# A change to a kernel

A Trainium2 kernel in raw Bass. Each change is traced through the code before it is run; then its result is given, and at the end why.

## The inputs

From the reference program:

~~~python
kernel_name = 'mk_adj_resnorm_d1_adj_r2_4248be'
_drawn_inputs = setup_inputs
def setup_inputs(seed: int=0):
    np.random.seed(seed)
    _w = jnp.asarray
    def _rec_inputs():
        import jax
        import jax.numpy as jnp
        _gk = jax.random.key(seed)
        x = 7.22e-05 + 1 * jax.random.normal(jax.random.fold_in(_gk, 1), (32, 256, 256), jnp.float32)
        _a = jax.random.bernoulli(jax.random.fold_in(_gk, 2), 0.0078125, (32, 256, 256))
        _a = jnp.logical_or(_a, jnp.swapaxes(_a, -1, -2))
        _a = jnp.logical_or(_a, jnp.eye(256, dtype=bool))
        _af = _a.astype(jnp.float32)
        _af = _af * jax.random.uniform(jax.random.fold_in(_gk, 3), (32, 256, 256), jnp.float32, 0.05, 1)
        adj = _af
        return (x, adj)
    x, adj = _rec_inputs()
    def _L0_gnn_setup():
        import jax, jax.numpy as jnp
        import numpy as np
        EPS_LN = 1e-05
        def hypergraph_conv(x, adj, W, b):
            N, C, _ = adj.shape
            H = (adj != 0).astype(x.dtype)
            w = adj.reshape(N, -1)[:, :C]
            xw = jnp.einsum('ncd,hd->nch', x, W)
            Dn = jnp.einsum('nce,ne->nc', H, w)
            Dn = jnp.where(Dn > 0, 1.0 / Dn, 0.0)
            Be = H.sum(axis=1)
            Be = jnp.where(Be > 0, 1.0 / Be, 0.0)
            m = Be[:, :, None] * jnp.einsum('nce,nch->neh', H, xw)
            out = Dn[:, :, None] * jnp.einsum('nce,neh->nch', H, m)
            return out + b
        def layer_norm(x, g, b):
            mu = jnp.mean(x, axis=-1, keepdims=True)
            var = jnp.var(x, axis=-1, keepdims=True)
            return (x - mu) * jax.lax.rsqrt(var + EPS_LN) * g + b
        key = jax.random.key(seed)
        ks = jax.random.split(key, 4)
        N, C, Din, Dh, Dout = (16, 512, 256, 512, 256)
        x = jax.random.normal(ks[0], (N, C, Din), dtype=jnp.float32)
        adj = jax.random.uniform(ks[1], (N, C, C), dtype=jnp.float32, minval=0.1, maxval=1.0)
        W1 = jax.random.normal(ks[2], (Dh, Din), dtype=jnp.float32) * (1.0 / np.sqrt(Din))
        b1 = jnp.zeros((Dh,), dtype=jnp.float32)
        gamma = jnp.ones((Dh,), dtype=jnp.float32)
        beta = jnp.zeros((Dh,), dtype=jnp.float32)
        W2 = jax.random.normal(ks[3], (Dout, Dh), dtype=jnp.float32) * (1.0 / np.sqrt(Dh))
        b2 = jnp.zeros((Dout,), dtype=jnp.float32)
        return {'x': x, 'adj': adj, 'W1': W1, 'b1': b1, 'gamma': gamma, 'beta': beta, 'W2': W2, 'b2': b2}
    _L0_gnn_all = _L0_gnn_setup()
    _L0_gnn_in = {k: v for k, v in _L0_gnn_all.items() if k in ('W1', 'b1', 'gamma', 'beta', 'W2', 'b2')}
    del _L0_gnn_all
    return {'x': x, 'adj': adj, 'L0_gnn_W1': _L0_gnn_in['W1'], 'L0_gnn_b1': _L0_gnn_in['b1'], 'L0_gnn_gamma': _L0_gnn_in['gamma'], 'L0_gnn_beta': _L0_gnn_in['beta'], 'L0_gnn_W2': _L0_gnn_in['W2'], 'L0_gnn_b2': _L0_gnn_in['b2']}
def setup_inputs(seed=0):
    import zlib
    import numpy as np
    out = dict(_drawn_inputs(seed))
    spreads = {'L0_gnn_b1': (0.0, 0.1),
     'L0_gnn_gamma': (1.0, 0.2),
     'L0_gnn_beta': (0.0, 0.1),
     'L0_gnn_b2': (0.0, 0.1)}
    factors = {}
    for name, (base, spread) in spreads.items():
        noise = np.random.default_rng([zlib.crc32(name.encode()), seed]).standard_normal(out[name].shape)
        drawn = base * np.exp(spread * noise) if base else spread * noise
        out[name] = jnp.asarray(drawn.astype(out[name].dtype))
    for name, factor in factors.items():
        out[name] = (out[name] * factor).astype(out[name].dtype)
    return out
~~~

## The kernel

This version passes the check below.

~~~python
from contextlib import ExitStack
import concourse.bass as bass
from concourse import mybir
ALU = mybir.AluOpType
ACT = mybir.ActivationFunctionType
F32 = mybir.dt.float32
F32R = mybir.dt.float32r
BF16 = mybir.dt.bfloat16
AX_X = mybir.AxisListType.X
P = 128
EPS = 1e-5
SUMS = 32
TINY = 1.1754944e-38
def hypergraph_resnorm_kernel(nc, x, adj, W1, b1, gamma, beta, W2, b2, out):
    N, C, DI = x.shape
    DH = W1.shape[0]
    DO = W2.shape[0]
    CT, ET, DT, HT_, OT = C // P, C // P, DI // P, DH // P, DO // P
    assert C == 2 * P and DI == DO == 2 * P and DH == 4 * P and N % 2 == 0 and N >= 12
    x_rows = x.rearrange("n (p t) d -> n p t d", t=CT)
    adj_rows = adj.rearrange("n (p t) e -> n p t e", t=CT)
    out_rows = out.rearrange("n (p t) d -> n p t d", t=CT)
    with ExitStack() as ctx:
        def sb(name, shape, dt=F32):
            return ctx.enter_context(nc.sbuf_tensor(name, shape, dt))
        def bank(name, shape):
            return ctx.enter_context(nc.psum_tensor(name, shape, F32))
        def sem(name):
            return ctx.enter_context(nc.semaphore(name))
        ident = sb("ident", [P, P])
        ident_b = sb("ident_b", [P, P], BF16)
        ones = sb("ones", [P, P])
        eps = sb("eps", [P, 1])
        w1_in = sb("w1_in", [P, HT_, DI])
        w2_in = sb("w2_in", [P, OT, DH])
        gamma_all = sb("gamma_all", [P, DH])
        beta_all = sb("beta_all", [P, DH])
        wrow_in = sb("wrow_in", [N, C])
        b1_all = sb("b1_all", [P, DH])
        b2_all = sb("b2_all", [P, DO])
        edge_w = sb("edge_w", [P, ET, N, 2], F32R)
        w1_hi = sb("w1_hi", [P, DT, DH], F32R)
        w1_lo = sb("w1_lo", [P, DT, DH], F32R)
        w2_g = sb("w2_g", [P, OT, DH])
        w2_part = sb("w2_part", [P, OT, DH // SUMS])
        w2_sum = sb("w2_sum", [P, OT])
        w2_shift = sb("w2_shift", [P, OT])
        w2_c = sb("w2_c", [P, OT, DH])
        w2_b = sb("w2_b", [P, OT, DH])
        beta_col = sb("beta_col", [P, OT])
        beta_rep = sb("beta_rep", [P, OT, P])
        w2_hi = sb("w2_hi", [P, HT_, DO], F32R)
        w2_lo = sb("w2_lo", [P, HT_, DO], F32R)
        beta_w2 = sb("beta_w2", [P, DO])
        x_in = [sb(f"x_in{j}", [P, CT, DI]) for j in range(2)]
        adj_in = [sb(f"adj_in{j}", [P, CT, C]) for j in range(2)]
        res = [sb(f"res{j}", [P, CT, DO]) for j in range(2)]
        t_sb = [sb(f"t_sb{j}", [P, CT, DO]) for j in range(2)]
        out_sb = [sb(f"out_sb{j}", [P, CT, DO]) for j in range(2)]
        a_hi = [sb(f"a_hi{j}", [P, CT, C], F32R) for j in range(2)]
        a_lo = [sb(f"a_lo{j}", [P, CT, C], F32R) for j in range(2)]
        node_inv = [sb(f"node_inv{j}", [P, CT]) for j in range(2)]
        h = sb("h", [P, CT, C], BF16)
        ht = sb("ht", [P, ET, C], F32R)
        edge_n = sb("edge_n", [P, ET])
        edge_n1 = sb("edge_n1", [P, ET])
        edge_inv = sb("edge_inv", [P, ET])
        edge_inv_hi = sb("edge_inv_hi", [P, ET], F32R)
        edge_inv_lo = sb("edge_inv_lo", [P, ET])
        hb_hi = sb("hb_hi", [P, ET, C + 2], F32R)
        hb_lo = sb("hb_lo", [P, ET, C], F32R)
        node_w = sb("node_w", [P, CT])
        node_w1 = sb("node_w1", [P, CT])
        node_r = sb("node_r", [P, CT])
        x_hi = sb("x_hi", [P, CT, DI], F32R)
        x_lo = sb("x_lo", [P, CT, DI], F32R)
        x2 = sb("x2", [P, CT, DO])
        p_hi = sb("p_hi", [P, DT, C], F32R)
        p_lo = sb("p_lo", [P, DT, C], F32R)
        v = sb("v", [P, CT, DH])
        r = sb("r", [P, CT, DH])
        st = sb("st", [P, 2 * CT, 6])
        mv = sb("mv", [P, 2 * CT, 2])
        sd = sb("sd", [P, 2 * CT])
        sd_inv = sb("sd_inv", [P, 2 * CT])
        newton_a = sb("newton_a", [P, 2 * CT])
        newton_b = sb("newton_b", [P, 2 * CT])
        rstd = sb("rstd", [P, 2 * CT])
        shift = sb("shift", [P, CT])
        spare = sb("spare", [P, 3])
        r_hi = sb("r_hi", [P, HT_, C], F32R)
        r_lo = sb("r_lo", [P, HT_, C], F32R)
        y = sb("y", [P, CT, DO])
        y_hi = sb("y_hi", [P, CT, DO], F32R)
        y_lo = sb("y_lo", [P, CT, DO], F32R)
        zr = [bank(f"zr{k}", [P, 512]) for k in range(2)]
        ys = [bank(f"ys{t}", [P, 512]) for t in range(2)]
        aps = bank("aps", [P, CT, 512])
        qs = bank("qs", [P, 512])
        ts = ctx.enter_context(nc.psum_tensor("ts", [P, 1024], BF16))
        z_ps = zr
        r_ps = [b[:, :].rearrange("p (k c) -> p k c", k=2) for b in zr]
        y_ps = [b[:, 0:DO] for b in ys]
        a_ps = aps[:, :, 0:C]
        d_ps = aps[:, :, C:C + 2]
        p_ps = aps[:, 0, :].rearrange("p (k c) -> p k c", k=DT)
        q_ps = qs[:, :].rearrange("p (t o) -> p t o", t=CT)
        t_ps = ts[:, 0:ET * C].rearrange("p (k c) -> p k c", k=ET)
        w1_ps = zr
        w2_ps = [b[:, :].rearrange("p (k o) -> p k o", k=2) for b in ys]
        wcol_ps = qs[:, DO:DO + ET * N].rearrange("p (k n) -> p k n", k=ET)
        beta_ps = qs[:, 0:DO]
        s_wrow = sem("s_edge_weights_loaded")
        s_w1 = sem("s_w1_loaded")
        s_w2 = sem("s_w2_loaded")
        s_gamma = sem("s_gamma_loaded")
        s_beta = sem("s_beta_loaded")
        s_b1 = sem("s_b1_loaded")
        s_b2 = sem("s_b2_loaded")
        s_zeroed = sem("s_zeroed")
        s_ones = sem("s_ones_made")
        s_const = sem("s_const_made")
        s_root = sem("s_root_taken")
        s_ewT = sem("s_edge_w_transposed")
        s_ewh = sem("s_edge_w_hi")
        s_ewl = sem("s_edge_w_lo")
        s_w1T = sem("s_w1_transposed")
        s_w1h = sem("s_w1_hi")
        s_w1l = sem("s_w1_lo")
        s_w2g = sem("s_w2_gamma")
        s_w2s = sem("s_w2_sums")
        s_w2m = sem("s_w2_means")
        s_w2c = sem("s_w2_centred")
        s_w2T = sem("s_w2_transposed")
        s_w2h = sem("s_w2_hi")
        s_w2l = sem("s_w2_lo")
        s_w2b = sem("s_w2_beta")
        s_bsum = sem("s_beta_sums")
        s_brep = sem("s_beta_rep")
        s_bT = sem("s_beta_w2_spread")
        s_bw2 = sem("s_beta_w2")
        x_loaded = [sem(f"x_loaded{j}") for j in range(2)]
        adj_loaded = [sem(f"adj_loaded{j}") for j in range(2)]
        out_stored = [sem(f"out_stored{j}") for j in range(2)]
        h_done = sem("h_done")
        edge_w_done = sem("edge_w_done")
        T_done = sem("T_done")
        A_tile = sem("A_tile")
        P_done = sem("P_done")
        Z_tile = sem("Z_tile")
        R_half = sem("R_half")
        Y_tile = sem("Y_tile")
        Q_done = sem("Q_done")
        ht_tile = sem("ht_tile")
        edge_n1_done = sem("edge_n1_done")
        edge_inv_done = sem("edge_inv_done")
        edge_hi_done = sem("edge_hi_done")
        edge_lo_done = sem("edge_lo_done")
        hb_hi_done = sem("hb_hi_done")
        hb_lo_done = sem("hb_lo_done")
        a_hi_tile = sem("a_hi_tile")
        a_lo_tile = sem("a_lo_tile")
        node_w_tile = sem("node_w_tile")
        node_w1_done = sem("node_w1_done")
        node_r_done = sem("node_r_done")
        node_inv_done = sem("node_inv_done")
        x_hi_done = sem("x_hi_done")
        x_lo_done = sem("x_lo_done")
        x2_done = sem("x2_done")
        res_done = sem("res_done")
        p_hi_done = sem("p_hi_done")
        p_lo_done = sem("p_lo_done")
        v_tile = sem("v_tile")
        r_tile = sem("r_tile")
        st1_tile = sem("st1_tile")
        r_hi_tile = sem("r_hi_tile")
        r_lo_tile = sem("r_lo_tile")
        y_tile = sem("y_tile")
        y_hi_tile = sem("y_hi_tile")
        y_lo_tile = sem("y_lo_tile")
        t_tile = sem("t_tile")
        st2_tile = sem("st2_tile")
        mv_done = sem("mv_done")
        sd_done = sem("sd_done")
        sd_inv_done = sem("sd_inv_done")
        newton_a_done = sem("newton_a_done")
        newton_b_done = sem("newton_b_done")
        rstd_done = sem("rstd_done")
        shift_done = sem("shift_done")
        out_tile = sem("out_tile")
        def known(m, j):
            return not isinstance(m, int) or 0 <= 2 * m + j < N
        def ones_(m, j):
            return 2 * m + (j + 1)
        def tiles(m, j, t):
            return 4 * m + (2 * j + t + 1)
        def loads(m, j):
            return 16 * m + 16 * (j // 2 + 1)
        def wait(eng, s, value):
            if not isinstance(value, int) or value > 0:
                eng.wait_ge(s, value)
        def run(eng, slot, setup=None, ahead=2):
            slot(-1, 0)
            if setup:
                setup()
            slot(-1, 1)
            for m in range(2):
                slot(m, 0)
                slot(m, 1)
            whole = (N - ahead) // 2
            with eng.Fori(2, whole) as m:
                slot(m, 0)
                slot(m, 1)
            for m in range(whole, N // 2):
                slot(m, 0)
                slot(m, 1)
            slot(N // 2, 0)
            slot(N // 2, 1)
        block = ctx.enter_context(nc.Block())
        @block.sync
        def _(sp):
            def load_x(m, j):
                if known(m, j):
                    sp.dma_start(x_in[j % 2][:, :, :], x_rows[2 * m + j]).then_inc(x_loaded[j % 2], 16)
            def load_adj(m, j):
                if known(m, j):
                    sp.dma_start(adj_in[j % 2][:, :, :], adj_rows[2 * m + j]).then_inc(adj_loaded[j % 2], 16)
            def rows(a):
                return a.rearrange("(a d) -> a d", a=1).broadcast_to([P, a.shape[0]])
            load_adj(0, 0)
            sp.dma_start(wrow_in[:, :], adj[:, 0, :]).then_inc(s_wrow, 16)
            load_x(0, 0)
            sp.dma_start(w1_in[:, :, :], W1.rearrange("(k p) d -> p k d", p=P)).then_inc(s_w1, 16)
            sp.dma_start(w2_in[:, :, :], W2.rearrange("(k p) h -> p k h", p=P)).then_inc(s_w2, 16)
            sp.dma_start(gamma_all[:, :], rows(gamma)).then_inc(s_gamma, 16)
            load_adj(0, 1)
            sp.dma_start(b2_all[:, :], rows(b2)).then_inc(s_b2, 16)
            sp.dma_start(b1_all[:, :], rows(b1)).then_inc(s_b1, 16)
            sp.dma_start(beta_all[:, :], rows(beta)).then_inc(s_beta, 16)
            load_x(0, 1)
            def slot(m, j):
                if known(m, j + 4) and known(m, j + 2):
                    wait(sp, h_done, ones_(m, j + 2))
                    load_adj(m, j + 4)
                if known(m, j + 3) and known(m, j + 1):
                    wait(sp, x_hi_done, ones_(m, j + 1))
                    wait(sp, x_lo_done, ones_(m, j + 1))
                    wait(sp, x2_done, ones_(m, j + 1))
                    load_x(m, j + 3)
                if known(m, j - 2):
                    wait(sp, out_tile, tiles(m, j - 2, 1))
                    sp.dma_start(out_rows[2 * m + (j - 2)], out_sb[j % 2][:, :, :]) \
                      .then_inc(out_stored[j % 2], 16)
            run(sp, slot, ahead=4)
            sp.wait_ge(out_stored[0], 16 * (N // 2))
            sp.wait_ge(out_stored[1], 16 * (N // 2))
        @block.tensor
        def _(pe):
            def transpose_h(m, j):
                wait(pe, h_done, ones_(m, j))
                wait(pe, ht_tile, tiles(m, j - 1, 1))
                for t in range(CT):
                    for k in range(ET):
                        ins = pe.transpose(t_ps[:, k, t * P:(t + 1) * P], h[:, t, k * P:(k + 1) * P],
                                           ident_b[:, :])
                ins.then_inc(T_done, 1)
            def build_a(m, j):
                wait(pe, hb_hi_done, ones_(m, j))
                wait(pe, hb_lo_done, ones_(m, j))
                wait(pe, edge_w_done, ones_(m, j))
                wait(pe, p_lo_done, ones_(m, j - 1))
                wait(pe, node_w_tile, tiles(m, j - 1, 1))
                for t in range(CT):
                    at = slice(t * P, (t + 1) * P)
                    for k in range(ET):
                        pe.matmul(aps[:, t, 0:C + 2], ht[:, k, at], hb_hi[:, k, :], start=(k == 0),
                                  stop=False)
                        ins = pe.matmul(a_ps[:, t, :], ht[:, k, at], hb_lo[:, k, :], start=False,
                                        stop=(k == ET - 1))
                    ins.then_inc(A_tile, 1)
            def aggregate_x(m, j):
                wait(pe, x_hi_done, ones_(m, j))
                wait(pe, x_lo_done, ones_(m, j))
                wait(pe, a_hi_tile, tiles(m, j, 1))
                wait(pe, a_lo_tile, tiles(m, j, 0))
                wait(pe, node_w_tile, tiles(m, j, 0))
                n = j % 2
                for k in range(DT):
                    at = slice(k * P, (k + 1) * P)
                    for t in range(CT):
                        for xx in (x_hi, x_lo):
                            pe.matmul(p_ps[:, k, :], xx[:, t, at], a_hi[n][:, t, :],
                                      start=(t == 0 and xx is x_hi), stop=False)
                    for t in range(CT):
                        if k == 0 and t == 1:
                            wait(pe, a_lo_tile, tiles(m, j, 1))
                        ins = pe.matmul(p_ps[:, k, :], x_hi[:, t, at], a_lo[n][:, t, :], start=False,
                                        stop=(t == CT - 1))
                ins.then_inc(P_done, 1)
            def hidden(m, j):
                wait(pe, p_hi_done, ones_(m, j))
                wait(pe, r_lo_tile, tiles(m, j - 1, 1))
                for t in range(CT):
                    at = slice(t * P, (t + 1) * P)
                    for k in range(DT):
                        for w in (w1_hi, w1_lo):
                            pe.matmul(z_ps[t][:, :], p_hi[:, k, at], w[:, k, :],
                                      start=(k == 0 and w is w1_hi), stop=False)
                    if t == 0:
                        wait(pe, p_lo_done, ones_(m, j))
                    for k in range(DT):
                        ins = pe.matmul(z_ps[t][:, :], p_lo[:, k, at], w1_hi[:, k, :], start=False,
                                        stop=(k == DT - 1))
                    ins.then_inc(Z_tile, 1)
            def transpose_r(m, j):
                wait(pe, v_tile, tiles(m, j, 1))
                for t in range(CT):
                    wait(pe, r_tile, tiles(m, j, t))
                    for k in range(HT_):
                        ins = pe.transpose(r_ps[k // 2][:, k % 2, t * P:(t + 1) * P],
                                           r[:, t, k * P:(k + 1) * P], ident[:, :])
                        if t == CT - 1 and k % 2:
                            ins.then_inc(R_half, 1)
            def project(m, j, t):
                wait(pe, y_tile, tiles(m, j - 1, t))
                at = slice(t * P, (t + 1) * P)
                for k in range(HT_):
                    if t == 0 and k % 2 == 0:
                        wait(pe, r_hi_tile, tiles(m, j, k // 2))
                    for w in (w2_hi, w2_lo):
                        pe.matmul(y_ps[t], r_hi[:, k, at], w[:, k, :],
                                  start=(k == 0 and w is w2_hi), stop=False)
                for k in range(HT_):
                    if t == 0 and k % 2 == 0:
                        wait(pe, r_lo_tile, tiles(m, j, k // 2))
                    ins = pe.matmul(y_ps[t], r_lo[:, k, at], w2_hi[:, k, :], start=False,
                                    stop=(k == HT_ - 1))
                ins.then_inc(Y_tile, 1)
            def aggregate_y(m, j):
                wait(pe, t_tile, tiles(m, j - 1, 1))
                wait(pe, y_hi_tile, tiles(m, j, 1))
                n = j % 2
                for t in range(CT):
                    at = slice(t * P, (t + 1) * P)
                    for k in range(CT):
                        for a in (a_hi, a_lo):
                            pe.matmul(q_ps[:, t, :], a[n][:, k, at], y_hi[:, k, :],
                                      start=(k == 0 and a is a_hi), stop=False)
                    if t == 0:
                        wait(pe, y_lo_tile, tiles(m, j, 1))
                    for k in range(CT):
                        ins = pe.matmul(q_ps[:, t, :], a_hi[n][:, k, at], y_lo[:, k, :], start=False,
                                        stop=(k == CT - 1))
                ins.then_inc(Q_done, 1)
            def setup():
                pe.wait_ge(s_wrow, 16)
                for k in range(ET):
                    ins = pe.transpose(wcol_ps[:, k, :], wrow_in[:, k * P:(k + 1) * P], ident[0:N, 0:N])
                ins.then_inc(s_ewT, 1)
                pe.wait_ge(s_w1, 16)
                for d in range(DT):
                    for k in range(HT_):
                        ins = pe.transpose(w1_ps[d][:, k * P:(k + 1) * P], w1_in[:, k, d * P:(d + 1) * P],
                                           ident[:, :])
                    ins.then_inc(s_w1T, 1)
                pe.wait_ge(s_ewl, 1)
            def setup_w2():
                pe.wait_ge(s_w2c, OT)
                for k in range(HT_):
                    for o in range(OT):
                        ins = pe.transpose(w2_ps[k // 2][:, k % 2, o * P:(o + 1) * P],
                                           w2_c[:, o, k * P:(k + 1) * P], ident[:, :])
                    if k % 2:
                        ins.then_inc(s_w2T, 1)
            def setup_beta():
                pe.wait_ge(s_brep, OT)
                for o in range(OT):
                    ins = pe.transpose(beta_ps[:, o * P:(o + 1) * P], beta_rep[:, o, :], ident[:, :])
                ins.then_inc(s_bT, 1)
            def slot(m, j):
                if known(m, j):
                    if isinstance(m, int) and 2 * m + j == 0:
                        pe.wait_ge(s_w1h, DT)
                        pe.wait_ge(s_w1l, DT)
                    hidden(m, j)
                if isinstance(m, int) and 2 * m + j == 0:
                    setup_w2()
                if known(m, j - 1):
                    if isinstance(m, int) and 2 * m + j == 1:
                        pe.wait_ge(s_bw2, 1)
                    aggregate_y(m, j - 1)
                if known(m, j + 1):
                    build_a(m, j + 1)
                if known(m, j):
                    transpose_r(m, j)
                if known(m, j + 2):
                    transpose_h(m, j + 2)
                if known(m, j + 1):
                    aggregate_x(m, j + 1)
                if isinstance(m, int) and 2 * m + j == 0:
                    setup_beta()
                if isinstance(m, int) and 2 * m + j == 0:
                    pe.wait_ge(s_w2h, 2)
                    pe.wait_ge(s_w2l, 2)
                if known(m, j):
                    project(m, j, 0)
                if known(m, j):
                    project(m, j, 1)
            pe.wait_ge(s_const, 3)
            run(pe, slot, setup)
        @block.vector
        def _(dve):
            def setup():
                dve.wait_ge(s_ewT, 1)
                dve.tensor_copy(edge_w[:, :, :, 0], wcol_ps).then_inc(s_ewh, 1)
                dve.wait_ge(s_ewh, 1)
                dve.tensor_tensor(edge_w[:, :, :, 1], wcol_ps, edge_w[:, :, :, 0].bitcast(F32),
                                  ALU.subtract).then_inc(s_ewl, 1)
                edge_weight(0, 0)
                for d in range(DT):
                    dve.wait_ge(s_w1h, d + 1)
                    dve.tensor_tensor(w1_lo[:, d, :], w1_ps[d][:, :], w1_hi[:, d, :].bitcast(F32),
                                      ALU.subtract).then_inc(s_w1l, 1)
            def setup_w2_sums():
                dve.wait_ge(s_w2g, OT)
                dve.tensor_reduce(w2_part[:, :, :], w2_g[:, :, :].rearrange("p o (a b) -> p o a b", b=SUMS),
                                  AX_X, ALU.add).then_inc(s_w2s, 1)
            def setup_w2_centre():
                dve.wait_ge(s_w2s, 1)
                dve.tensor_reduce(w2_sum[:, :], w2_part[:, :, :], AX_X, ALU.add).then_inc(s_w2s, 1)
                dve.wait_ge(s_w2s, 2)
                dve.tensor_scalar(w2_shift[:, :], w2_sum[:, :], -1.0 / DH, None, ALU.mult).then_inc(s_w2m, 1)
                dve.wait_ge(s_w2m, 1)
                for o in range(OT):
                    dve.tensor_scalar(w2_c[:, o, :], w2_g[:, o, :], w2_shift[:, o:o + 1], None,
                                      ALU.add).then_inc(s_w2c, 1)
            def setup_w2():
                for k in range(2):
                    dve.wait_ge(s_w2h, k + 1)
                    dve.tensor_tensor(w2_lo[:, 2 * k:2 * k + 2, :], w2_ps[k],
                                      w2_hi[:, 2 * k:2 * k + 2, :].bitcast(F32),
                                      ALU.subtract).then_inc(s_w2l, 1)
            def setup_beta_row():
                dve.wait_ge(s_bT, 1)
                dve.tensor_copy(beta_w2[:, :], beta_ps).then_inc(s_bw2, 1)
            def conv1_out(m, j, t):
                if t == 0:
                    wait(dve, node_inv_done, ones_(m, j))
                    wait(dve, R_half, tiles(m, j - 1, 1))
                    if isinstance(m, int) and 2 * m + j == 0:
                        dve.wait_ge(s_b1, 16)
                wait(dve, r_tile, tiles(m, j - 1, t))
                wait(dve, Z_tile, tiles(m, j, t))
                dve.scalar_tensor_tensor(v[:, t, :], z_ps[t][:, :], node_inv[j % 2][:, t:t + 1],
                                         b1_all[:, :], ALU.mult, ALU.add).then_inc(v_tile, 1)
            def stats1(m, j, t):
                wait(dve, r_tile, tiles(m, j, t))
                wait(dve, mv_done, ones_(m, j - 1))
                dve.bn_stats(st[:, t, :], r[:, t, :]).then_inc(st1_tile, 1)
            def stats2(m, j, t):
                wait(dve, t_tile, tiles(m, j, t))
                wait(dve, mv_done, ones_(m, j + 1))
                dve.bn_stats(st[:, CT + t, :], t_sb[j % 2][:, t, :]).then_inc(st2_tile, 1)
            def columns(m, j):
                return (0 if known(m, j) else CT), (2 * CT if known(m, j - 2) else CT)
            def before_means(m, j):
                if known(m, j):
                    wait(dve, st1_tile, tiles(m, j, 1))
                if known(m, j - 2):
                    wait(dve, st2_tile, tiles(m, j - 2, 1))
                wait(dve, sd_done, ones_(m, j - 1))
                wait(dve, newton_a_done, ones_(m, j - 1))
                wait(dve, shift_done, ones_(m, j - 3))
            def means(m, j):
                a, b = columns(m, j)
                for c in range(a, b):
                    ins = dve.bn_aggr(mv[:, c, :], st[:, c, :])
                ins.then_inc(mv_done, 1)
            def invert(m, j):
                a, b = columns(m, j)
                wait(dve, sd_done, ones_(m, j))
                wait(dve, rstd_done, ones_(m, j - 1))
                dve.reciprocal(sd_inv[:, a:b], sd[:, a:b]).then_inc(sd_inv_done, 1)
            def newton1(m, j):
                a, b = columns(m, j)
                wait(dve, sd_inv_done, ones_(m, j))
                wait(dve, newton_b_done, ones_(m, j - 1))
                dve.scalar_tensor_tensor(newton_a[:, a:b], mv[:, a:b, 1], EPS, sd_inv[:, a:b],
                                         ALU.add, ALU.mult).then_inc(newton_a_done, 1)
            def newton2(m, j):
                a, b = columns(m, j)
                wait(dve, newton_a_done, ones_(m, j))
                wait(dve, rstd_done, ones_(m, j - 1))
                dve.scalar_tensor_tensor(newton_b[:, a:b], newton_a[:, a:b], -0.5, sd_inv[:, a:b],
                                         ALU.mult, ALU.mult).then_inc(newton_b_done, 1)
            def newton3(m, j):
                a, b = columns(m, j)
                wait(dve, newton_b_done, ones_(m, j))
                if known(m, j - 1):
                    wait(dve, y_tile, tiles(m, j - 1, 1))
                wait(dve, out_tile, tiles(m, j - 3, 1))
                dve.scalar_tensor_tensor(rstd[:, a:b], newton_b[:, a:b], 1.5, sd_inv[:, a:b],
                                         ALU.add, ALU.mult).then_inc(rstd_done, 1)
            def shifts(m, j):
                wait(dve, rstd_done, ones_(m, j))
                wait(dve, out_tile, tiles(m, j - 3, 1))
                dve.scalar_tensor_tensor(shift[:, :], mv[:, CT:, 0], -1.0, rstd[:, CT:],
                                         ALU.mult, ALU.mult).then_inc(shift_done, 1)
            def conv2_out(m, j, t):
                if t == 0:
                    wait(dve, Q_done, ones_(m, j))
                    wait(dve, res_done, ones_(m, j))
                wait(dve, out_tile, tiles(m, j - 2, t))
                dve.scalar_tensor_tensor(t_sb[j % 2][:, t, :], q_ps[:, t, :], node_inv[j % 2][:, t:t + 1],
                                         res[j % 2][:, t, :], ALU.mult, ALU.add).then_inc(t_tile, 1)
            def split_r(m, j, k):
                wait(dve, r_hi_tile, tiles(m, j, k))
                wait(dve, Y_tile, tiles(m, j - 1, 1))
                dve.tensor_tensor(r_lo[:, 2 * k:2 * k + 2, :], r_ps[k],
                                  r_hi[:, 2 * k:2 * k + 2, :].bitcast(F32), ALU.subtract).then_inc(r_lo_tile, 1)
            def split_a(m, j, t):
                wait(dve, a_hi_tile, tiles(m, j, t))
                if t == 0:
                    wait(dve, Q_done, ones_(m, j - 2))
                dve.tensor_tensor(a_lo[j % 2][:, t, :], a_ps[:, t, :], a_hi[j % 2][:, t, :].bitcast(F32),
                                  ALU.subtract).then_inc(a_lo_tile, 1)
            def project_out(m, j, t):
                if t == 0:
                    wait(dve, rstd_done, ones_(m, j))
                if isinstance(m, int) and 2 * m + j == 0:
                    dve.wait_ge(s_bw2, 1)
                wait(dve, Y_tile, tiles(m, j, t))
                wait(dve, y_lo_tile, tiles(m, j - 1, t))
                wait(dve, y_hi_tile, tiles(m, j - 1, t))
                dve.scalar_tensor_tensor(y[:, t, :], y_ps[t], rstd[:, t:t + 1], beta_w2[:, :],
                                         ALU.mult, ALU.add).then_inc(y_tile, 1)
            def node_weight(m, j, t):
                wait(dve, a_hi_tile, tiles(m, j, t))
                wait(dve, node_inv_done, ones_(m, j - 1))
                dve.tensor_reduce(node_w[:, t:t + 1], d_ps[:, t, :], AX_X, ALU.add).then_inc(node_w_tile, 1)
            def node_guard(m, j):
                wait(dve, node_w_tile, tiles(m, j, 1))
                dve.tensor_scalar(node_w1[:, :], node_w[:, :], TINY, None, ALU.max).then_inc(node_w1_done, 1)
            def node_recip(m, j):
                wait(dve, node_w1_done, ones_(m, j))
                dve.reciprocal(node_r[:, :], node_w1[:, :]).then_inc(node_r_done, 1)
            def node_inverse(m, j):
                wait(dve, node_r_done, ones_(m, j))
                wait(dve, t_tile, tiles(m, j - 2, 1))
                dve.scalar_tensor_tensor(node_inv[j % 2][:, :], node_w[:, :], 0.0, node_r[:, :],
                                         ALU.is_gt, ALU.mult).then_inc(node_inv_done, 1)
            def incidence(m, j):
                wait(dve, adj_loaded[j % 2], loads(m, j))
                wait(dve, T_done, ones_(m, j - 1))
                dve.tensor_scalar(h[:, :, :], adj_in[j % 2][:, :, :], 0.0, None,
                                  ALU.not_equal).then_inc(h_done, 1)
            def edge_weight(m, j):
                if isinstance(m, int) and 2 * m + j == 0:
                    dve.wait_ge(s_ewl, 1)
                wait(dve, A_tile, tiles(m, j - 1, 1))
                if isinstance(m, int):
                    w = edge_w[:, :, 2 * m + j, :]
                else:
                    w = edge_w[:, :, bass.ds(2 * m + j, 1), :].rearrange("p k n h -> p k (n h)")
                dve.tensor_scalar(hb_hi[:, :, C:C + 2], w.bitcast(F32), 1.0, None, ALU.mult) \
                   .then_inc(edge_w_done, 1)
            def edge_guard(m, j):
                wait(dve, ht_tile, tiles(m, j, 1))
                dve.tensor_scalar(edge_n1[:, :], edge_n[:, :], 1.0, None, ALU.max).then_inc(edge_n1_done, 1)
            def edge_recip(m, j):
                wait(dve, edge_n1_done, ones_(m, j))
                dve.reciprocal(edge_inv[:, :], edge_n1[:, :]).then_inc(edge_inv_done, 1)
            def edge_split(m, j):
                wait(dve, edge_inv_done, ones_(m, j))
                dve.tensor_tensor(edge_inv_hi[:, :], edge_inv[:, :], ones[:, 0:ET],
                                   ALU.mult).then_inc(edge_hi_done, 1)
                wait(dve, edge_hi_done, ones_(m, j))
                dve.tensor_tensor(edge_inv_lo[:, :], edge_inv[:, :], edge_inv_hi[:, :].bitcast(F32),
                                   ALU.subtract).then_inc(edge_lo_done, 1)
            def hb_low(m, j):
                wait(dve, edge_lo_done, ones_(m, j))
                wait(dve, A_tile, tiles(m, j - 1, 1))
                dve.tensor_tensor(hb_lo[:, :, :], ht[:, :, :].bitcast(F32),
                                   edge_inv_lo[:, :].unsqueeze(2).broadcast_to([P, ET, C]),
                                   ALU.mult).then_inc(hb_lo_done, 1)
            def split_p(m, j):
                wait(dve, p_hi_done, ones_(m, j))
                wait(dve, Z_tile, tiles(m, j - 1, 1))
                dve.tensor_tensor(p_lo[:, :, :], p_ps, p_hi[:, :, :].bitcast(F32),
                                  ALU.subtract).then_inc(p_lo_done, 1)
            def slot(m, j):
                i = 2 * m + j if isinstance(m, int) else None
                rows = known(m, j) or known(m, j - 2)
                k = 2 * m + j - N + 1 if i else 0
                if known(m, j + 1) and i != -1:
                    edge_weight(m, j + 1)
                if known(m, j + 2):
                    incidence(m, j + 2)
                if known(m, j):
                    conv1_out(m, j, 0)
                    conv1_out(m, j, 1)
                if known(m, j):
                    stats1(m, j, 0)
                    if i != 0:
                        stats1(m, j, 1)
                if known(m, j + 1):
                    split_a(m, j + 1, 0)
                    node_weight(m, j + 1, 0)
                    split_a(m, j + 1, 1)
                    node_weight(m, j + 1, 1)
                if i == 0:
                    setup_w2()
                    stats1(m, j, 1)
                if rows:
                    before_means(m, j)
                last = known(m, j - 1) and not known(m, j)
                if known(m, j - 1) and not last:
                    conv2_out(m, j - 1, 0)
                elif rows:
                    dve.memset(spare[:, k:k + 1], 0.0)
                if rows:
                    means(m, j)
                if known(m, j):
                    split_r(m, j, 0)
                if rows:
                    invert(m, j)
                if known(m, j):
                    split_r(m, j, 1)
                if i == 0:
                    setup_beta_row()
                if rows:
                    newton1(m, j)
                if known(m, j - 1) and not last:
                    conv2_out(m, j - 1, 1)
                if rows:
                    newton2(m, j)
                if known(m, j + 2):
                    edge_guard(m, j + 2)
                if known(m, j + 1):
                    node_guard(m, j + 1)
                if rows:
                    newton3(m, j)
                if known(m, j + 2):
                    edge_recip(m, j + 2)
                if i == -2:
                    edge_split(m, j + 2)
                    hb_low(m, j + 2)
                if known(m, j + 1):
                    node_recip(m, j + 1)
                if i == -1:
                    setup_w2_sums()
                if known(m, j):
                    project_out(m, j, 0)
                if known(m, j + 1):
                    split_p(m, j + 1)
                if i == -1:
                    setup_w2_centre()
                if known(m, j):
                    project_out(m, j, 1)
                if known(m, j - 2):
                    shifts(m, j)
                if known(m, j + 1):
                    node_inverse(m, j + 1)
                if last:
                    conv2_out(m, j - 1, 0)
                    conv2_out(m, j - 1, 1)
                if known(m, j - 1):
                    stats2(m, j - 1, 0)
                    stats2(m, j - 1, 1)
            run(dve, slot, setup)
        @block.scalar
        def _(act):
            def setup():
                for d in range(DT):
                    act.wait_ge(s_w1T, d + 1)
                    act.copy(w1_hi[:, d, :], w1_ps[d][:, :]).then_inc(s_w1h, 1)
            def setup_w2():
                for k in range(2):
                    act.wait_ge(s_w2T, k + 1)
                    act.copy(w2_hi[:, 2 * k:2 * k + 2, :], w2_ps[k]).then_inc(s_w2h, 1)
            def setup_beta():
                act.wait_ge(s_w2b, OT)
                for o in range(OT):
                    act.activation(w2_b[:, o, :], w2_b[:, o, :], ACT.Copy,
                                   accum_out=beta_col[:, o:o + 1]).then_inc(s_bsum, 1)
            def incidence(m, j, k):
                if k == 0:
                    wait(act, T_done, ones_(m, j))
                    wait(act, A_tile, tiles(m, j - 1, 1))
                    wait(act, hb_lo_done, ones_(m, j - 1))
                    wait(act, hb_hi_done, ones_(m, j - 1))
                    wait(act, edge_n1_done, ones_(m, j - 1))
                act.activation(ht[:, k, :], t_ps[:, k, :], ACT.Copy,
                               accum_out=edge_n[:, k:k + 1]).then_inc(ht_tile, 1)
            def y_high(m, j, t):
                wait(act, y_tile, tiles(m, j, t))
                wait(act, Q_done, ones_(m, j - 1))
                act.copy(y_hi[:, t, :], y[:, t, :]).then_inc(y_hi_tile, 1)
            def relu(m, j, t):
                wait(act, v_tile, tiles(m, j, t))
                wait(act, R_half, tiles(m, j - 1, 1))
                wait(act, st1_tile, tiles(m, j - 1, t))
                act.activation(r[:, t, :], v[:, t, :], ACT.Relu).then_inc(r_tile, 1)
            def r_high(m, j, k):
                wait(act, R_half, tiles(m, j, k))
                wait(act, Y_tile, tiles(m, j - 1, 1))
                act.copy(r_hi[:, 2 * k:2 * k + 2, :], r_ps[k]).then_inc(r_hi_tile, 1)
            def deviations(m, j):
                a, b = (0 if known(m, j) else CT), (2 * CT if known(m, j - 2) else CT)
                wait(act, mv_done, ones_(m, j))
                wait(act, sd_inv_done, ones_(m, j - 1))
                act.activation(sd[:, a:b], mv[:, a:b, 1], ACT.Sqrt, bias=eps[:, 0:1]).then_inc(sd_done, 1)
            def a_high(m, j, t):
                wait(act, A_tile, tiles(m, j, t))
                if t == 0:
                    wait(act, Q_done, ones_(m, j - 2))
                act.copy(a_hi[j % 2][:, t, :], a_ps[:, t, :]).then_inc(a_hi_tile, 1)
            def p_high(m, j):
                wait(act, P_done, ones_(m, j))
                wait(act, Z_tile, tiles(m, j - 1, 1))
                act.copy(p_hi[:, :, :], p_ps).then_inc(p_hi_done, 1)
            def normalise(m, j, t):
                if t == 0:
                    wait(act, shift_done, ones_(m, j))
                    wait(act, out_stored[j % 2], loads(m, j - 2))
                act.activation(out_sb[j % 2][:, t, :], t_sb[j % 2][:, t, :], ACT.Identity,
                               bias=shift[:, t:t + 1], scale=rstd[:, CT + t:CT + t + 1]).then_inc(out_tile, 1)
            def x_high(m, j):
                wait(act, x_loaded[j % 2], loads(m, j))
                wait(act, P_done, ones_(m, j - 1))
                act.copy(x_hi[:, :, :], x_in[j % 2][:, :, :]).then_inc(x_hi_done, 1)
            def double(m, j):
                wait(act, x_loaded[j % 2], loads(m, j))
                wait(act, res_done, ones_(m, j - 1))
                act.activation(x2[:, :, :], x_in[j % 2][:, :, :], ACT.Copy, scale=2.0).then_inc(x2_done, 1)
            def slot(m, j):
                if known(m, j):
                    relu(m, j, 0)
                i = 2 * m + j if isinstance(m, int) else None
                if known(m, j + 1) and i != -1:
                    x_high(m, j + 1)
                if known(m, j):
                    relu(m, j, 1)
                if known(m, j + 1):
                    a_high(m, j + 1, 0)
                    a_high(m, j + 1, 1)
                if i == 0:
                    setup_w2()
                if known(m, j):
                    r_high(m, j, 0)
                    r_high(m, j, 1)
                if known(m, j) or known(m, j - 2):
                    deviations(m, j)
                if known(m, j + 2):
                    incidence(m, j + 2, 0)
                    incidence(m, j + 2, 1)
                if known(m, j + 1):
                    p_high(m, j + 1)
                if i == -2:
                    x_high(m, j + 2)
                if i == -1:
                    setup_beta()
                if known(m, j + 1):
                    double(m, j + 1)
                if known(m, j):
                    y_high(m, j, 0)
                    y_high(m, j, 1)
                if known(m, j - 2):
                    normalise(m, j - 2, 0)
                    normalise(m, j - 2, 1)
            act.wait_ge(s_const, 3)
            act.activation(sd[:, :], ones[:, 0:2 * CT], ACT.Sqrt, bias=eps[:, 0:1]).then_inc(s_root, 1)
            act.wait_ge(s_root, 1)
            run(act, slot, setup)
        @block.gpsimd
        def _(pool):
            def setup_w2():
                pool.wait_ge(s_w2, 16)
                pool.wait_ge(s_gamma, 16)
                for o in range(OT):
                    pool.tensor_tensor(w2_g[:, o, :], w2_in[:, o, :], gamma_all[:, :],
                                       ALU.mult).then_inc(s_w2g, 1)
            def setup_beta():
                pool.wait_ge(s_beta, 16)
                for o in range(OT):
                    pool.tensor_tensor(w2_b[:, o, :], w2_in[:, o, :], beta_all[:, :],
                                       ALU.mult).then_inc(s_w2b, 1)
            def setup_beta_rep():
                pool.wait_ge(s_bsum, 2)
                for o in range(OT):
                    pool.tensor_scalar(beta_rep[:, o, :], ones[:, :], beta_col[:, o:o + 1], 1.0,
                                       ALU.mult, ALU.mult).then_inc(s_brep, 1)
            def y_low(m, j, t):
                wait(pool, y_hi_tile, tiles(m, j, t))
                wait(pool, y_tile, tiles(m, j, t))
                wait(pool, Q_done, ones_(m, j - 1))
                pool.tensor_tensor(y_lo[:, t, :], y[:, t, :], y_hi[:, t, :].bitcast(F32),
                                   ALU.subtract).then_inc(y_lo_tile, 1)
            def hb_high(m, j):
                wait(pool, edge_inv_done, ones_(m, j))
                wait(pool, ht_tile, tiles(m, j, 1))
                wait(pool, A_tile, tiles(m, j - 1, 1))
                pool.tensor_tensor(hb_hi[:, :, 0:C], ht[:, :, :].bitcast(F32),
                                   edge_inv[:, :].unsqueeze(2).broadcast_to([P, ET, C]),
                                   ALU.mult).then_inc(hb_hi_done, 1)
            def edge_split(m, j):
                wait(pool, edge_inv_done, ones_(m, j))
                pool.tensor_tensor(edge_inv_hi[:, :], edge_inv[:, :], ones[:, 0:ET],
                                   ALU.mult).then_inc(edge_hi_done, 1)
                wait(pool, edge_hi_done, ones_(m, j))
                pool.tensor_tensor(edge_inv_lo[:, :], edge_inv[:, :], edge_inv_hi[:, :].bitcast(F32),
                                   ALU.subtract).then_inc(edge_lo_done, 1)
            def hb_low(m, j):
                wait(pool, edge_lo_done, ones_(m, j))
                wait(pool, A_tile, tiles(m, j - 1, 1))
                pool.tensor_tensor(hb_lo[:, :, :], ht[:, :, :].bitcast(F32),
                                   edge_inv_lo[:, :].unsqueeze(2).broadcast_to([P, ET, C]),
                                   ALU.mult).then_inc(hb_lo_done, 1)
            def x_low(m, j):
                wait(pool, x_hi_done, ones_(m, j))
                wait(pool, x_loaded[j % 2], loads(m, j))
                wait(pool, P_done, ones_(m, j - 1))
                pool.tensor_tensor(x_lo[:, :, :], x_in[j % 2][:, :, :], x_hi[:, :, :].bitcast(F32),
                                   ALU.subtract).then_inc(x_lo_done, 1)
            def residual(m, j):
                if isinstance(m, int) and 2 * m + j == 0:
                    pool.wait_ge(s_b2, 16)
                wait(pool, x2_done, ones_(m, j))
                wait(pool, t_tile, tiles(m, j - 2, 1))
                pool.tensor_tensor(res[j % 2][:, :, :], x2[:, :, :],
                                   b2_all[:, :].unsqueeze(1).broadcast_to([P, CT, DO]),
                                   ALU.add).then_inc(res_done, 1)
            def slot(m, j):
                i = 2 * m + j if isinstance(m, int) else None
                if known(m, j + 1) and i != -1:
                    hb_low(m, j + 1)
                    x_low(m, j + 1)
                if i == -1:
                    setup_w2()
                    setup_beta()
                if i == 0:
                    setup_beta_rep()
                if known(m, j):
                    residual(m, j)
                if known(m, j + 2):
                    hb_high(m, j + 2)
                if i == -2:
                    x_low(m, j + 2)
                elif known(m, j + 2):
                    edge_split(m, j + 2)
                if known(m, j):
                    y_low(m, j, 0)
                    y_low(m, j, 1)
            pool.memset(ident[:, :], 0.0).then_inc(s_zeroed, 1)
            pool.memset(ones[:, :], 1.0).then_inc(s_ones, 1)
            pool.wait_ge(s_zeroed, 1)
            pool.affine_select(out=ident[:, :], in_=ident[:, :], compare_op=ALU.not_equal, fill=1.0,
                               base=0, pattern=[[-1, P]], channel_multiplier=1).then_inc(s_const, 1)
            pool.memset(eps[:, :], EPS).then_inc(s_const, 1)
            pool.wait_ge(s_const, 2)
            pool.wait_ge(s_ones, 1)
            pool.tensor_copy(ident_b[:, :], ident[:, :]).then_inc(s_const, 1)
            run(pool, slot)
_INS = ["x", "adj", "L0_gnn_W1", "L0_gnn_b1", "L0_gnn_gamma", "L0_gnn_beta", "L0_gnn_W2", "L0_gnn_b2"]
def kernel(**inputs):
    import numpy as _np
    import concourse.bacc as _bacc
    from concourse import mybir as _mybir
    from concourse.bass_utils import run_bass_kernel_spmd as _run
    nc = _bacc.Bacc("TRN2", target_bir_lowering=False, num_devices=1)
    arrays, args = {}, []
    for name in _INS:
        a = _np.ascontiguousarray(inputs[name])
        arrays[f"in_{name}_dram"] = a
        args.append(nc.dram_tensor(f"in_{name}_dram", a.shape, _mybir.dt.from_np(a.dtype),
                                   kind="ExternalInput").ap())
    shape = arrays["in_x_dram"].shape
    args.append(nc.dram_tensor("out_0_dram", shape, _mybir.dt.from_np(_np.dtype("float32")),
                               kind="ExternalOutput").ap())
    hypergraph_resnorm_kernel(nc, *args)
    r = _run(nc, [arrays], core_ids=[0])
    return r.results[0]["out_0_dram"]
~~~

## The check

Each version is built for the chip and then run in the instruction-level simulator with its race detector on. The run must end, and the outputs must be finite and agree with the reference within bounds. A version can fail by a data race, a semaphore race, a deadlock, NaN or inf, wrong values, a read of memory that it has not written, or a refusal by the build. The simulator fills memory that was never written with NaN and refuses most reads of bytes that still belong to an earlier tile.

## Change 1, to the kernel above

~~~diff
--- before.py
+++ after.py
@@ -352,11 +352,15 @@
                         ins = pe.matmul(q_ps[:, t, :], a_hi[n][:, k, at], y_lo[:, k, :], start=False,
                                         stop=(k == CT - 1))
                 ins.then_inc(Q_done, 1)
+            def warm_up(times):
+                for _ in range(times):
+                    pe.transpose(y_ps[0][:, 0:P], ident[:, :], ident[:, :])
             def setup():
                 pe.wait_ge(s_wrow, 16)
                 for k in range(ET):
                     ins = pe.transpose(wcol_ps[:, k, :], wrow_in[:, k * P:(k + 1) * P], ident[0:N, 0:N])
                 ins.then_inc(s_ewT, 1)
+                warm_up(4)
                 pe.wait_ge(s_w1, 16)
                 for d in range(DT):
                     for k in range(HT_):
@@ -407,6 +411,7 @@
                 if known(m, j):
                     project(m, j, 1)
             pe.wait_ge(s_const, 3)
+            warm_up(9)
             run(pe, slot, setup)
         @block.vector
         def _(dve):
~~~

### Trace

1. Hunks in order.
- Hunk 1a: new `warm_up(times)` on TensorE. Each trip issues `pe.transpose(y_ps[0][:, 0:P], ident[:, :], ident[:, :])`. It writes PSUM tensor `ys0`, columns 0..127, fp32, and reads `ident` as both operands. It has no semaphore increment or wait.
- Hunk 1b: `warm_up(4)` inside `setup`, after the `s_ewT` increment and before `pe.wait_ge(s_w1, 16)`.
- Hunk 2: `warm_up(9)` after `pe.wait_ge(s_const, 3)` and before `run(pe, slot, setup)`.

2. Operand legality. `y_ps[0]` is `ys[0][:, 0:DO]`, shape [128, 256]. Slicing `[:, 0:P]` gives [128, 128] fp32, which is 512 bytes per partition inside one 2 KiB bank. The input is SBUF fp32 [128, 128], and so is the identity. The Trainium skill page "PSUM — Partial Sum Buffer" states that a transpose writes its input dtype uncast: fp32 in and fp32 out agree. TensorE only reads `ident`, so using it twice writes nothing in SBUF. No memory is allocated.

3. Is `ident` complete before the first read? GpSimd memsets it (`s_zeroed`), waits, then runs `affine_select(...).then_inc(s_const, 1)`, the `eps` memset (+1), and after `wait_ge(s_const, 2)` the `ident_b` copy (+1). There are three increments in total, so `s_const` = 3 includes the `affine_select`. `warm_up(9)` follows `pe.wait_ge(s_const, 3)`. Nothing writes `ident` afterwards.

4. TensorE order at the start: 9 transposes into `ys0`, then `slot(-1, 0)`. There 2m+j = -2 and only `known(-1, 2)` holds, so it runs `transpose_h` of graph 0 into `ts`. Then `setup`: `wcol_ps` (in `qs`), 4 transposes into `ys0`, and the W1 transposes into `zr`. Then `slot(-1, 1)` runs `build_a`, `transpose_h` and `aggregate_x` on `aps` and `ts`. None of these neighbours uses `ys0`.

5. Can another engine touch `ys0` while a warm-up writes it? The aliases are `y_ps[0]` and `w2_ps[0]`.
- ScalarE: `act.copy(w2_hi[...], w2_ps[0])` after `act.wait_ge(s_w2T, 1)`.
- VectorE: the `w2_lo` subtraction after `dve.wait_ge(s_w2h, 1)`, and `project_out` after `Y_tile`.
- `s_w2T` first rises on the k = 1, o = 1 transpose of `setup_w2` in slot (0, 0), well after all 13 warm-ups. The Trainium skill page "TensorE: Matmul & The Clock Gate" states that matmuls start and end in program order and that a transpose is a matmul. So `s_w2T` ≥ 1 implies every warm-up has finished, and the later reads chain from it.

During `warm_up(4)`, VectorE may read `wcol_ps` in `qs` and ScalarE may read `t_ps` in `ts`. Those are different banks: `zr` 2, `ys` 2, `aps` 2, `qs` 1 and `ts` 1 make 8 banks of 2 KiB with no sharing.

6. Write after write on TensorE. The warm-ups repeat the same bytes with no semaphore between them, and `setup_w2` at k = 0, o = 0 rewrites `w2_ps[0][:, 0, 0:128]`, which is columns 0..127 of `ys0`. All of them are full 128-row transposes, so no two row tiles meet in the bank. By the order in step 5, the W2 data lands last. The printed lines do not show how the race detector treats such pairs. On the chip, program-order completion orders them.

7. Do leftover identity values or written-bits leak into results? The question is whether the W2 transpose could add onto the identity. The PSUM page says an fp32 transpose sets the bits on its outputs, and that several transposes packed in one bank each carry the first flag and so overwrite. The flag that `pe.transpose` emits is not printed. The kernel's own loop constrains it: `transpose_r` writes `r_ps` over `zr` after `hidden` matmuls have set the bits there and left Z data, and correct results require an overwrite. The W2 transposes are the same call, so they replace the identity. `setup_w2` covers all 512 columns of `ys0` (k = 0, 1 with o = 0, 1) before any read. `project` for graphs 0, 15 and 31 opens with `start=(k == 0 and w is w2_hi)`, which clears the bank bits each time.

8. Semaphores. None is added, moved or removed. `ins.then_inc(s_ewT, 1)` executes before `warm_up(4)`, and `warm_up` does not rebind `ins`. The warm-ups contain no waits, so they cannot close a cycle. `setup` runs once, outside `Fori(2, 15)`, and the counts in `ones_` and `tiles` stay as they were.

9. Weighing. The riskiest new access is the unsignalled write to `ys0` columns 0..127, which `w2_ps[0]` aliases. It is closed by `act.wait_ge(s_w2T, k + 1)`, whose increment sits on a later TensorE transpose. The read of `ident` is closed by `pe.wait_ge(s_const, 3)`. The change only adds array activity, and the version is expected to pass.

Verdict before the run: it passes the check (chance of passing: 92 in 100).

### Result

The version passed the check.

## Why change 1 passed

A near version failed with a data race:

~~~text
PsumBankConflict: PSUM bank conflict (core 0): DVE READ(qs) and the earlier PE WRITE(qs) both use PSUM bank 6, partitions 0-31, and nothing orders them: the earlier instruction is PE instruction #26 and engine DVE is only synchronized with PE instructions through #18.
Prior Instruction I-208 :  PE Matmult out=[dt.float32@qs_set:[[512, 128], [1, 128]]] in=[dt.float32@ident_set:[[128, 128], [1, 128]], dt.float32@ident_set:[[128, 128], [1, 128]]] start_tensor_calc=True stop_tensor_calc=True is_transpose=True tile_size=(128, 128) tile_position=(0, 0) 
[cut]
~~~

From that version to this one:

~~~diff
--- before.py
+++ after.py
@@ -355,5 +355,5 @@
             def warm_up(times):
                 for _ in range(times):
-                    pe.transpose(beta_ps[:, 0:P], ident[:, :], ident[:, :])
+                    pe.transpose(y_ps[0][:, 0:P], ident[:, :], ident[:, :])
             def setup():
                 pe.wait_ge(s_wrow, 16)
@@ -361,5 +361,5 @@
                     ins = pe.transpose(wcol_ps[:, k, :], wrow_in[:, k * P:(k + 1) * P], ident[0:N, 0:N])
                 ins.then_inc(s_ewT, 1)
-                warm_up(8)
+                warm_up(4)
                 pe.wait_ge(s_w1, 16)
                 for d in range(DT):
@@ -412,5 +412,5 @@
                     project(m, j, 1)
             pe.wait_ge(s_const, 3)
-            warm_up(12)
+            warm_up(9)
             run(pe, slot, setup)
         @block.vector
~~~

The risk was the PSUM bank of the unsignalled warm-up transposes. The deciding rule is in the Trainium skill page "PSUM — Partial Sum Buffer", and the message applies it: two engines may not touch one bank and quadrant unordered, even at disjoint columns.

The near version wrote `beta_ps[:, 0:P]`, columns 0..127 of `qs`. `wcol_ps` is columns 256..319 of that bank, and VectorE reads it after `dve.wait_ge(s_ewT, 1)` while `warm_up(8)` follows the increment. The message fits: VectorE is synchronized through #18, likely the transpose carrying `s_ewT`, and #26 is eight instructions later, the last of `warm_up(8)`. The reader is likely the `edge_w` copy or the subtraction after it.

The passing kernel also writes `beta_ps`, in `setup_beta`, but after `pe.wait_ge(s_ewl, 1)`, which covers both `wcol_ps` reads.

This version holds through `pe.transpose(y_ps[0][:, 0:P], ...)`, in `ys[0]`. The first access there by another engine is the ScalarE copy behind `act.wait_ge(s_w2T, k + 1)`. That increment sits on a later `setup_w2` transpose, and the same page states that matmuls complete in program order. `setup_w2` rewrites all 512 columns first. Lowering the count to 4 with `beta_ps` kept would leave the bank shared (not run).

The trace in hindsight. Step 5 decided it: it listed the aliases of `ys0`, chained their readers to `s_w2T`, and noted that VectorE reads `qs` during `warm_up(4)`, in another bank. The message's bank 6 for `qs` agrees with its count of 2 + 2 + 2 banks before it.

Two steps rested on unprinted behaviour. Step 6 left open how the race detector treats repeated TensorE writes to the same bytes; the pass shows it accepts these. Step 7 inferred the transpose flag from `transpose_r`; the message prints `start_tensor_calc=True` on a warm-up transpose of the near version, which agrees with that inference. On the chip (not run), the ordering rests on the skill pages cited.

To carry over. When dummy TensorE instructions without a semaphore increment are added, map their PSUM destination to its whole bank, list every alias, and check that each access by another engine to the same bank and quadrant either completed before a wait that precedes them or waits, directly or through a chain of other engines' waits and increments, on an increment that sits on a later TensorE matmul, transpose or drain. Disjoint columns of one bank and quadrant do not separate two engines.
